# Pairwise layout of the expert output rows in DRAM, with the row tags, copy offsets and the final gather reworked to match

A Trainium2 kernel in raw Bass, reviewed for correctness before it was run.

## The reference

~~~python
import numpy as np
import jax
import jax.numpy as jnp
def _softmax(x, axis=-1):
    return jax.nn.softmax(x, axis=axis)
def _gelu(x):
    return jax.nn.gelu(x, approximate=True)
def _silu(x):
    return jax.nn.silu(x)
def _sigmoid(x):
    return jax.nn.sigmoid(x)
def _layernorm(x, axis=-1, eps=1e-05):
    m = jnp.mean(x, axis=axis, keepdims=True)
    v = jnp.var(x, axis=axis, keepdims=True)
    return (x - m) / jnp.sqrt(v + eps)
def _scatter_add(tgt, idx, src, axis=0):
    return tgt.at[idx].add(src)
def _segment_sum(src, seg, n):
    return jax.ops.segment_sum(src, seg, n)
kernel_name = 'mk_xattn_ffn_d1_seqx_r4_bff9a6'
def setup_inputs(seed: int=0):
    np.random.seed(seed)
    _w = jnp.asarray
    def _rec_inputs():
        import jax
        import jax.numpy as jnp
        _rk = jax.random.key(seed)
        x = -0.0002928 + 1 * jax.random.normal(jax.random.fold_in(_rk, 1), (8, 112, 256), jnp.float32)
        _lenS = 112 - jax.random.randint(jax.random.fold_in(_rk, 7), (8,), 0, max(1, 112 // 4) + 1, jnp.int32)
        _lenS2 = 375 - jax.random.randint(jax.random.fold_in(_rk, 8), (8,), 0, max(1, 375 // 4) + 1, jnp.int32)
        _ctx_1024P = jax.random.normal(jax.random.fold_in(_rk, 11), (8, 16, 256), jnp.float32)
        _ctx_1024c = jax.random.dirichlet(jax.random.fold_in(_rk, 511), 0.3 * jnp.ones((16,), jnp.float32), (8, 375))
        _ctx_1024t = jnp.einsum('bsk,bkd->bsd', _ctx_1024c, _ctx_1024P)
        _ctx_1024t = _ctx_1024t * jax.lax.rsqrt(jnp.mean(jnp.square(_ctx_1024t)) + 1e-12) * 0.953939
        ctx_1024 = -1.39393e-06 + 0.999914 * (_ctx_1024t + 0.3 * jax.random.normal(jax.random.fold_in(_rk, 611), (8, 375, 256), jnp.float32))
        _validS = jnp.arange(112)[None, :] < _lenS[:, None]
        _validS2 = jnp.arange(375)[None, :] < _lenS2[:, None]
        _causal = jnp.tril(jnp.ones((112, 112), dtype=bool))
        mask_Bx1xSxS2_ff0 = jnp.where(jnp.ones((8, 1, 112, 375), dtype=bool), 0.0, -1000000000.0).astype(jnp.float32)
        return (x, ctx_1024, mask_Bx1xSxS2_ff0)
    x, ctx_1024, mask_Bx1xSxS2_ff0 = _rec_inputs()
    def _L0_xattn_setup():
        import jax, jax.numpy as jnp
        import numpy as np
        HIDDEN = 256
        HEADS = 16
        N, T1, T2 = (2, 512, 512)
        def _split_heads(x):
            n, t, e = x.shape
            return x.reshape(n, t, HEADS, e // HEADS).transpose(0, 2, 1, 3)
        key = jax.random.key(seed)
        k1, k2, k3, k4 = jax.random.split(key, 4)
        q = jax.random.normal(k1, (N, T1, HIDDEN), dtype=jnp.float32)
        encoder_k = jax.random.normal(k2, (N, T2, HIDDEN), dtype=jnp.float32)
        encoder_v = jax.random.normal(k3, (N, T2, HIDDEN), dtype=jnp.float32)
        encoder_attention_mask = jnp.zeros((N, 1, T2, T2), dtype=jnp.float32)
        wo_w = jax.random.normal(k4, (HIDDEN, HIDDEN), dtype=jnp.float32) * (1.0 / np.sqrt(HIDDEN))
        wo_b = jnp.zeros((HIDDEN,), dtype=jnp.float32)
        return {'q': q, 'encoder_k': encoder_k, 'encoder_v': encoder_v, 'encoder_attention_mask': encoder_attention_mask, 'wo_w': wo_w, 'wo_b': wo_b}
    _L0_xattn_all = _L0_xattn_setup()
    _L0_xattn_in = {k: v for k, v in _L0_xattn_all.items() if k in ('wo_w', 'wo_b')}
    del _L0_xattn_all
    def _L0_ffn_setup():
        import jax, jax.numpy as jnp
        import numpy as np
        DIM = 256
        INTER = 128
        E = 32
        TOPK = 4
        GROUPS = 8
        TOPK_GROUPS = 4
        SHARED_INTER = 2 * INTER
        ROUTE_SCALE = 1.0
        B, S = (8, 1024)
        def _gate(xf, gw, gb):
            T = xf.shape[0]
            scores = jax.nn.softmax((xf @ gw + gb).astype(jnp.float32), axis=-1)
            original_scores = scores
            scores_g = scores.reshape(T, GROUPS, E // GROUPS)
            group_scores = jnp.sum(jax.lax.top_k(scores_g, 2)[0], axis=-1)
            gidx = jax.lax.top_k(group_scores, TOPK_GROUPS)[1]
            keep = jnp.zeros((T, GROUPS), bool).at[jnp.arange(T)[:, None], gidx].set(True)
            masked = jnp.where(keep[:, :, None], scores_g, -jnp.inf).reshape(T, E)
            indices = jax.lax.top_k(masked, TOPK)[1]
            weights = jnp.take_along_axis(original_scores, indices, axis=1) * ROUTE_SCALE
            return (weights.astype(xf.dtype), indices)
        key = jax.random.key(seed)
        ks = jax.random.split(key, 16)
        def xav(k, shape):
            fan_in, fan_out = (shape[-2], shape[-1])
            lim = np.sqrt(6.0 / (fan_in + fan_out))
            return jax.random.uniform(k, shape, jnp.float32, -lim, lim)
        return {'x': jax.random.normal(ks[0], (B, S, DIM), jnp.float32), 'gw': xav(ks[1], (DIM, E)), 'gb': jnp.zeros((E,), jnp.float32), 'w1': xav(ks[2], (E, DIM, INTER)), 'b1': jnp.zeros((E, INTER), jnp.float32), 'w3': xav(ks[3], (E, DIM, INTER)), 'b3': jnp.zeros((E, INTER), jnp.float32), 'w2': xav(ks[4], (E, INTER, DIM)), 'b2': jnp.zeros((E, DIM), jnp.float32), 'sw1': xav(ks[5], (DIM, SHARED_INTER)), 'sb1': jnp.zeros((SHARED_INTER,), jnp.float32), 'sw3': xav(ks[6], (DIM, SHARED_INTER)), 'sb3': jnp.zeros((SHARED_INTER,), jnp.float32), 'sw2': xav(ks[7], (SHARED_INTER, DIM)), 'sb2': jnp.zeros((DIM,), jnp.float32)}
    _L0_ffn_all = _L0_ffn_setup()
    _L0_ffn_in = {k: v for k, v in _L0_ffn_all.items() if k in ('gw', 'gb', 'w1', 'b1', 'w3', 'b3', 'w2', 'b2', 'sw1', 'sb1', 'sw3', 'sb3', 'sw2', 'sb2')}
    del _L0_ffn_all
    return {'x': x, 'ctx_1024': ctx_1024, 'mask_Bx1xSxS2_ff0': mask_Bx1xSxS2_ff0, 'L0_xattn_wo_w': _L0_xattn_in['wo_w'], 'L0_xattn_wo_b': _L0_xattn_in['wo_b'], 'L0_ffn_gw': _L0_ffn_in['gw'], 'L0_ffn_gb': _L0_ffn_in['gb'], 'L0_ffn_w1': _L0_ffn_in['w1'], 'L0_ffn_b1': _L0_ffn_in['b1'], 'L0_ffn_w3': _L0_ffn_in['w3'], 'L0_ffn_b3': _L0_ffn_in['b3'], 'L0_ffn_w2': _L0_ffn_in['w2'], 'L0_ffn_b2': _L0_ffn_in['b2'], 'L0_ffn_sw1': _L0_ffn_in['sw1'], 'L0_ffn_sb1': _L0_ffn_in['sb1'], 'L0_ffn_sw3': _L0_ffn_in['sw3'], 'L0_ffn_sb3': _L0_ffn_in['sb3'], 'L0_ffn_sw2': _L0_ffn_in['sw2'], 'L0_ffn_sb2': _L0_ffn_in['sb2']}
def reference(x, ctx_1024, mask_Bx1xSxS2_ff0, L0_xattn_wo_w, L0_xattn_wo_b, L0_ffn_gw, L0_ffn_gb, L0_ffn_w1, L0_ffn_b1, L0_ffn_w3, L0_ffn_b3, L0_ffn_w2, L0_ffn_b2, L0_ffn_sw1, L0_ffn_sb1, L0_ffn_sw3, L0_ffn_sb3, L0_ffn_sw2, L0_ffn_sb2):
    import jax
    import jax.numpy as jnp
    def _L0_xattn_ref(q, encoder_k, encoder_v, encoder_attention_mask, wo_w, wo_b):
        import jax, jax.numpy as jnp
        import numpy as np
        HIDDEN = 256
        HEADS = 16
        N, T1, T2 = (2, 512, 512)
        def _split_heads(x):
            n, t, e = x.shape
            return x.reshape(n, t, HEADS, e // HEADS).transpose(0, 2, 1, 3)
        qh = _split_heads(q)
        kh = _split_heads(encoder_k)
        vh = _split_heads(encoder_v)
        scores = jnp.einsum('bhqd,bhkd->bhqk', qh, kh) + encoder_attention_mask
        weights = jax.nn.softmax(scores, axis=-1)
        ctx = jnp.einsum('bhqk,bhkd->bhqd', weights, vh)
        ctx = ctx.transpose(0, 2, 1, 3).reshape(q.shape[0], q.shape[1], -1)
        return jax.nn.relu(ctx @ wo_w.T + wo_b)
    def _L0_ffn_ref(x, gw, gb, w1, b1, w3, b3, w2, b2, sw1, sb1, sw3, sb3, sw2, sb2):
        import jax, jax.numpy as jnp
        import numpy as np
        DIM = 256
        INTER = 128
        E = 32
        TOPK = 4
        GROUPS = 8
        TOPK_GROUPS = 4
        SHARED_INTER = 2 * INTER
        ROUTE_SCALE = 1.0
        B, S = (8, 1024)
        def _gate(xf, gw, gb):
            T = xf.shape[0]
            scores = jax.nn.softmax((xf @ gw + gb).astype(jnp.float32), axis=-1)
            original_scores = scores
            scores_g = scores.reshape(T, GROUPS, E // GROUPS)
            group_scores = jnp.sum(jax.lax.top_k(scores_g, 2)[0], axis=-1)
            gidx = jax.lax.top_k(group_scores, TOPK_GROUPS)[1]
            keep = jnp.zeros((T, GROUPS), bool).at[jnp.arange(T)[:, None], gidx].set(True)
            masked = jnp.where(keep[:, :, None], scores_g, -jnp.inf).reshape(T, E)
            indices = jax.lax.top_k(masked, TOPK)[1]
            weights = jnp.take_along_axis(original_scores, indices, axis=1) * ROUTE_SCALE
            return (weights.astype(xf.dtype), indices)
        shape = x.shape
        xf = x.reshape(-1, DIM)
        T = xf.shape[0]
        weights, indices = _gate(xf, gw, gb)
        cw = jnp.zeros((T, E), xf.dtype).at[jnp.arange(T)[:, None], indices].add(weights)
        def body(y, p):
            w1e, b1e, w3e, b3e, w2e, b2e, we = p
            h = jax.nn.silu(xf @ w1e + b1e) * (xf @ w3e + b3e)
            return (y + we[:, None] * (h @ w2e + b2e), None)
        y0 = jnp.zeros_like(xf)
        y, _ = jax.lax.scan(body, y0, (w1, b1, w3, b3, w2, b2, cw.T))
        z = jax.nn.silu(xf @ sw1 + sb1) * (xf @ sw3 + sb3) @ sw2 + sb2
        return (y + z).reshape(shape)
    x = x + _L0_xattn_ref(_layernorm(x, axis=-1), ctx_1024, ctx_1024, mask_Bx1xSxS2_ff0, L0_xattn_wo_w, L0_xattn_wo_b)
    x = x + _L0_ffn_ref(_layernorm(x, axis=-1), L0_ffn_gw, L0_ffn_gb, L0_ffn_w1, L0_ffn_b1, L0_ffn_w3, L0_ffn_b3, L0_ffn_w2, L0_ffn_b2, L0_ffn_sw1, L0_ffn_sb1, L0_ffn_sw3, L0_ffn_sb3, L0_ffn_sw2, L0_ffn_sb2)
    return x
_drawn_inputs = setup_inputs
def setup_inputs(seed=0):
    import zlib
    import numpy as np
    out = dict(_drawn_inputs(seed))
    spreads = {'L0_xattn_wo_b': (0.0, 0.1),
     'L0_ffn_gb': (0.0, 0.328),
     'L0_ffn_b1': (0.0, 0.587),
     'L0_ffn_b3': (0.0, 0.608),
     'L0_ffn_b2': (0.0, 0.354),
     'L0_ffn_sb1': (0.0, 0.1),
     'L0_ffn_sb3': (0.0, 0.1),
     'L0_ffn_sb2': (0.0, 0.1)}
    factors = {}
    for name, (base, spread) in spreads.items():
        noise = np.random.default_rng([zlib.crc32(name.encode()), seed]).standard_normal(out[name].shape)
        drawn = base * np.exp(spread * noise) if base else spread * noise
        out[name] = jnp.asarray(drawn.astype(out[name].dtype))
    for name, factor in factors.items():
        out[name] = (out[name] * factor).astype(out[name].dtype)
    return out
~~~

## The kernel before

This version passed the check below.

Parts that the change does not touch are left out, as marked.

~~~python
from contextlib import ExitStack
import concourse.bass as bass
from concourse import mybir
ALU = mybir.AluOpType
ACT = mybir.ActivationFunctionType
AX = mybir.AxisListType
F32 = mybir.dt.float32
F32R = mybir.dt.float32r
U32 = mybir.dt.uint32
I32 = mybir.dt.int32
P = 128
BANK = 512
HEADS = 16
TOPK = 4
KEEP_GROUPS = 4
GROUPS = 8
EPS = 1e-5
BIG = 3.0e38
def xattn_moe_kernel(nc, x, ctx, mask, wo_w, wo_b, gw, gb, w1, b1, w3, b3, w2, b2,
                     sw1, sb1, sw3, sb3, sw2, sb2, out):
    B, S, D = x.shape
    SK = ctx.shape[1]
    SKE = SK + SK % 2
    KT = 3
    KP = SK // KT
    DH = D // HEADS
    DK = D // P
    E, _, INTER = w1.shape
    VC = 32
    NSH = sw1.shape[1] // INTER
    NE = E + NSH
    GE = E // GROUPS
    T = B * S
    NCH = 2
    CB = B // NCH
    CT = CB * S
    assert KP * KT == SK and INTER == P and DK == 2 and DH == 16 and NSH == 2 and CT <= BANK and B % 2 == 0
    HPQ = 4
    QPB = HEADS // HPQ
    NQ = B * QPB
    RING = 2 * HPQ
    WARM = 6
    POOL_HEADS, ACT_HEADS = (0, 1, 2), (3,)
    def ring_units():
        units = [("k0", 0), ("q", 0), ("k1", 0)]
        for p in range(NQ + 1):
            if p:
                units += [("prob", HPQ * (p - 1) + j) for j in range(HPQ)]
            units += closing(p)
        return units + [("ctxT", B - 1)]
    def closing(p):
        b, r = p // QPB, p % QPB
        if p < NQ and r < 3 and b + 1 < B:
            return [(("k0", "k1", "q")[r], b + 1)]
        if p < NQ and r == 3 and b:
            return [("ctxT", b - 1)]
        return []
    UNIT = {u: n for n, u in enumerate(ring_units())}
    PART = P
    NBLK = -(-((TOPK * T + E * (PART - 1)) // PART) * PART // P)
    NWORD = -(-NBLK * P // (4 * PART))
    LIM = -(-T // PART)
    SHARES = (4, 2, 2, 2)
    STEP = 32
    N_ZERO = -(-NBLK // 4)
    DR = D + 8
    TAG = D + TOPK
    xs = nc.dram_tensor("expert_rows", (NBLK * P, DR), F32, kind="Internal").ap()
    ys = nc.dram_tensor("expert_out", (TOPK * T + NBLK * P, D), F32, kind="Internal").ap()
    with ExitStack() as st:
        def sb(name, shape, dt=F32):
            return st.enter_context(nc.sbuf_tensor(name, shape, dt))
        def sem(name):
            return st.enter_context(nc.semaphore(name))
        ps = st.enter_context(nc.psum_tensor("ps", [P, 8, BANK], F32))
        ident = sb("ident", [P, P])
        normed = sb("normed", [S, B, DR])
        x2 = sb("x2", [S, B, D])
        gw_sb = sb("gw_sb", [P, DK, E])
        gb_sb = sb("gb_sb", [S, E])
        b1T = sb("b1T", [P, NE])
# ... lines 82 to 138 left out
        xs_zero = sem("xs_zero")
        places = sem("places")
        tags_ok = sem("tags_ok")
        empty_ok = sem("empty_ok")
        shared_in = sem("shared_in")
        weights_in = sem("weights_in")
        S_BANK, T_BANK, SUM_BANK, AUX_BANK = 0, HPQ, HPQ + 2, HPQ + 3
        LOGITS = SUM_BANK
# ... lines 147 to 151 left out
        def attention(block, sba):
# ... lines 153 to 173 left out
            def _(sp):
# ... lines 175 to 188 left out
                sp.dma_start(wo_raw[:], wo_w.rearrange("(t p) d -> p t d", p=P)).then_inc(wo_in, 16)
                sp.dma_start(wob[:], wo_b.rearrange("(o d) -> o d", o=1).to_broadcast([S, D])).then_inc(const_in, 16)
                sp.dma_start(gw_sb[:], gw.rearrange("(t p) e -> p t e", p=P)).then_inc(const_in, 16)
                sp.dma_start(gb_sb[:], gb.rearrange("(o d) -> o d", o=1).to_broadcast([S, E])).then_inc(const_in, 16)
                sp.wait_ge(b2_zero, 1)
                sp.dma_start(b2a[0:E, :], b2).then_inc(const_in, 16)
# ... lines 195 to 217 left out
                for b in range(2, B):
                    sp.wait_ge(ring_full, UNIT["k1", b - 2] + 1)
                    sp.wait_ge(values_ok, b - 1)
                    load_context(b)
                    sp.wait_ge(masked, HEADS * (b - 1))
                    load_mask(b)
                    load_weights(b - 2)
                    for n in range(N_ZERO * (b - 2) // (B - 2), N_ZERO * (b - 1) // (B - 2)):
                        clear_rows(n)
            @block.gpsimd
            def _(pool):
                pool.memset(ident[:], 0.0).then_inc(ident_zero, 1)
                pool.wait_ge(ident_zero, 1)
                pool.affine_select(out=ident[:], in_=ident[:], compare_op=ALU.not_equal, fill=1.0, base=0,
                                   pattern=[[-1, P]], channel_multiplier=1).then_inc(ident_ok, 1)
                pool.memset(b2a[:], 0.0).then_inc(b2_zero, 1)
                pool.memset(zero[:], 0.0).then_inc(zero_ok, 1)
                pool.iota(slot_i[:], [[P, NBLK]], base=0, channel_multiplier=1).then_inc(places, 1)
                pool.iota(tag_i[:], [[S, B]], base=0, channel_multiplier=1).then_inc(places, 1)
                pool.memset(normed[:, :, D:DR], 0.0).then_inc(places, 1)
                pool.memset(empty[:], -1.0).then_inc(empty_ok, 1)
                pool.wait_ge(places, 3)
                pool.tensor_copy(slot[:], slot_i[:]).then_inc(places, 1)
                pool.tensor_copy(normed[:, :, TAG], tag_i[:]).then_inc(tags_ok, 1)
                pool.wait_ge(places, 4)
                pool.wait_ge(empty_ok, 1)
                pool.tensor_copy(empty[:, :, 0], slot[:]).then_inc(empty_ok, 1)
                pool.tensor_scalar(empty[:, :, TOPK], slot[:], float(TOPK * T), None, ALU.add).then_inc(empty_ok, 1)
                pool.memset(vaug[:], 0.0).then_inc(values_zero, 1)
                pool.wait_ge(values_zero, 1)
                pool.memset(vaug[:, :, :, :, DH:DH + 1].rearrange("p a t h c -> p (a t h) c"), 1.0).then_inc(ones_ok, 1)
                pool.wait_ge(ones_ok, 1)
                def values(b):
                    pool.wait_ge(ctx_in[b % 2], 16 * (b // 2 + 1))
                    if b >= 2:
                        pool.wait_ge(valued, QPB * (b - 1))
                    pool.tensor_copy(vaug[:, b % 2, :, :, 0:DH],
                                     ctx_sb[:, b % 2].rearrange("p t (h c) -> p t h c", c=DH)).then_inc(values_ok, 1)
                for p in range(NQ):
                    for j in POOL_HEADS:
                        n = HPQ * p + j
                        pool.wait_ge(masked, n + 1)
                        pool.tensor_scalar(z[:, n % RING, :], z[:, n % RING, :], -1.0, zmax[:, n % RING:n % RING + 1],
                                           ALU.mult, ALU.add).then_inc(by_pool, 1)
                    if p == 0:
                        values(0)
# ... lines 264 to 266 left out
            def _(pe):
                def warm(n, bank=SUM_BANK):
                    for _ in range(n):
                        nc.tensor.matmul(ps[:, bank, :].rearrange("p (r c) -> p r c", c=P), ident[:],
                                         ident[:].unsqueeze(1).to_broadcast([P, BANK // P, P]), start=True, stop=True)
                def bank_of(unit):
                    n = UNIT[unit]
# ... lines 274 to 297 left out
                def turn_prob(n):
                    bank = bank_of(("prob", n))
                    p, j = n // HPQ, n % HPQ
                    if j in POOL_HEADS:
                        pe.wait_ge(by_pool, len(POOL_HEADS) * p + POOL_HEADS.index(j) + 1)
                    else:
                        pe.wait_ge(by_act, len(ACT_HEADS) * p + ACT_HEADS.index(j) + 1)
                    for c in range(KT):
                        ins = nc.tensor.transpose(bank[0:KP, c * S:(c + 1) * S], z[:, n % RING, c * KP:(c + 1) * KP],
# ... lines 307 to 316 left out
                def score(p):
# ... lines 318 to 324 left out
                    for j in range(HPQ):
                        rows = slice(32 * j, 32 * j + 32)
                        nc.tensor.matmul(ps[0:S, S_BANK + j, 0:SK], qT[rows, b % 2, g // 2, g % 2, :],
                                         kT[rows, b % 2, g // 2, :], start=True, stop=True).then_inc(scores, 1)
                def value(p):
                    b, g = p // QPB, p % QPB
# ... lines 331 to 479 left out
            def _(dve):
# ... lines 481 to 485 left out
                def variances(lo, hi):
                    for b in range(lo, hi):
                        ins = nc.vector.bn_aggr(mv[:, b, :], stats[:, b, :])
                    then_wait(ins)
                    nc.vector.tensor_scalar(veps[:, lo:hi], mv[:, lo:hi, 1], EPS, None, ALU.add).then_inc(var_ok, 1)
                def inverses(lo, hi, turn):
                    dve.wait_ge(std_ok, turn)
                    then_wait(nc.vector.reciprocal(rstd[:, lo:hi], std[:, lo:hi]))
                def normalise(b, src, done):
                    nc.vector.tensor_scalar(normed[:, b, 0:D], src[:, b, :], mv[:, b, 0:1], rstd[:, b:b + 1],
                                            ALU.subtract, ALU.mult).then_inc(done, 1)
                def mask_and_max(p):
                    b = p // QPB
# ... lines 499 to 507 left out
                def divide(b):
# ... lines 509 to 511 left out
                    for t in range(DK):
                        nc.vector.tensor_tensor(
                            att[:, t * P:(t + 1) * P].rearrange("s (j e c) -> s e j c", e=2, c=DH),
                            ps[0:S, AUX_BANK, 2 * t * P:2 * (t + 1) * P].rearrange("s (e j c) -> s e j c", e=2, c=VC)[:, :, :, 0:DH],
                            rsum[:, 8 * t:8 * t + 8].rearrange("s (e j) -> s e j", e=2).unsqueeze(3).to_broadcast([S, 2, 4, DH]),
                            ALU.mult).then_inc(att_ok, 1)
                def residual(b):
                    if b == 0:
# ... lines 520 to 522 left out
                    dve.wait_ge(prj_ok, b + 1)
                    then_wait(nc.vector.scalar_tensor_tensor(x2[:, b, :], prj[:], 0.0, x_sb[:, b, :], ALU.max, ALU.add))
                    then_wait(nc.vector.bn_stats(stats[:, b, :], x2[:, b, :]))
                dve.wait_ge(ident_ok, 1)
                for par in range(2):
# ... lines 528 to 561 left out
                for b in range(B - 1):
                    normalise(b, x2, xn_ok)
                residual(B - 1)
                variances(B - 1, B)
                inverses(B - 1, B, 4)
                normalise(B - 1, x2, xn_ok)
        gate_step = dve_step2
        scale_in = sem("scale_in")
# ... lines 570 to 590 left out
        xg_in = [sem(f"xg_in{q}") for q in range(4)]
        xg_turned = sem("xg_turned")
        xgT_ok = sem("xgT_ok")
        up_done = sem("up_done")
        biased = sem("biased")
        silued = sem("silued")
        h_ok = sem("h_ok")
        h_turned = sem("h_turned")
        hT_ok = sem("hT_ok")
        down_done = sem("down_done")
        y_ok = sem("y_ok")
        marks_in = sem("marks_in")
        to_ok = sem("to_ok")
        y_sent = [sem(f"y_sent{q}") for q in range(4)]
        gates_ok = sem("gates_ok")
        diag_ok = sem("diag_ok")
        added = sem("added")
        moved = sem("moved")
        rows_in = [[sem(f"rows_in{r}_{c}") for c in range(SHARES[r])] for r in range(TOPK)]
        summed = sem("summed")
        out_sent = sem("out_sent")
        def experts(block, sbe):
            b13 = sbe("b13", [P, E, 2 * INTER])
            ones = sbe("ones", [S, P], F32R)
            earlier = sbe("earlier", [S, S], F32R)
            lg = sbe("lg", [S, B, E])
            lmax = sbe("lmax", [S, B])
            ex = sbe("ex", [S, B, E])
            esum = sbe("esum", [S, B])
            sc = sbe("sc", [S, B, E])
            pmax = sbe("pmax", [S, B * GROUPS, 2])
            pmin = sbe("pmin", [S, B * GROUPS, 2])
            top1 = sbe("top1", [S, B * GROUPS])
            lowm = sbe("lowm", [S, B * GROUPS])
            highm = sbe("highm", [S, B * GROUPS])
            top2 = sbe("top2", [S, B * GROUPS])
            gs = sbe("gs", [S, B, GROUPS])
# ... lines 628 to 638 left out
            cw = sbe("cw", [S, B, NE])
            count1 = sbe("count1", [P, 4 * NWORD])
            copies = sbe("copies", [P, TOPK])
            full = sbe("full", [P, LIM])
            over = sbe("over", [P, E, LIM])
# ... lines 644 to 649 left out
            slots = sbe("slots", [S, B, TOPK], U32)
            gate = sbe("gate", [S, B, TOPK])
            passed = sbe("passed", [4 * NWORD, E])
            owner = sbe("owner", [4 * NWORD, 1])
# ... lines 654 to 666 left out
            BY_DVE, BY_PE = range(0, B // 2), range(B // 2, B)
            diag = xf[0:S].rearrange("p k c -> p (k c)").rearrange("p (n s) -> p n s", s=S)
            y_sb = hs[:].rearrange("p t c -> p (t c)")[:, 0:4 * D].rearrange("p (q d) -> p q d", d=D)
            hT = hs[:].rearrange("p t c -> p (t c)")[:, 4 * D:4 * (D + P)].rearrange("p (q d) -> p q d", d=P)
            rows = b13[0:S]
            ones1 = above[:].rearrange("s b e -> s (b e)")[:, 0:P]
            earlier1 = above[:].rearrange("s b e -> s (b e)")[:, P:P + S]
# ... lines 674 to 677 left out
            MARKS_AT, TO_AT = 6, 5
            GATES_AT = 10
            DIAG_AT = GATES_AT + 3 * TOPK + 1
# ... lines 681 to 684 left out
                    return range(j + 1, j + 3)
                return range(j + 2, min(j + 3, NBLK))
            T_BANKS, U_BANKS, H_BANK, Y_BANKS = (4, 5), (6, 7), 0, (2, 3)
            @block.sync
            def _(sp):
                sp.dma_start(b13[:, :, 0:INTER], b1.rearrange("(o e) i -> o e i", o=1).to_broadcast([P, E, INTER])).then_inc(scale_in, 16)
                sp.dma_start(b13[:, :, INTER:2 * INTER], b3.rearrange("(o e) i -> o e i", o=1).to_broadcast([P, E, INTER])).then_inc(scale_in, 16)
                def load(j):
                    if j >= 4:
                        sp.wait_ge(xg_turned, j - 3)
                    sp.dma_start(xg[:, j % 4, :], xs[P * j:P * (j + 1), 0:D]).then_inc(xg_in[j % 4], 16)
                sp.wait_ge(hs_ok, 2 * NSH)
                for j in range(NBLK):
                    if j < TOPK:
                        sp.wait_ge(scattered[TOPK - 1 - j], 16 * B)
                    load(j)
                    if j == MARKS_AT:
                        sp.dma_start(marks[:], xs.rearrange("(j p) d -> p j d", p=P)[:, :, D:DR]).then_inc(marks_in, 16)
                for r in reversed(range(TOPK)):
                    for q in range(4):
                        sp.wait_ge(y_sent[q], 16 * len(range(q, NBLK - r, 4)))
                    wide = B // SHARES[r]
                    for c in range(SHARES[r]):
                        sp.dma_start(rows[:, r * B + c * wide:r * B + (c + 1) * wide, :],
                                     ys[r * T + c * wide * S:r * T + (c + 1) * wide * S, :].rearrange("(b s) d -> s b d", s=S)
                                     ).then_inc(rows_in[r][c], 16)
                for b in range(B):
                    if b in BY_DVE:
                        sp.wait_ge(summed, (TOPK - 1) * len(BY_DVE) + b + 1)
                    else:
                        sp.wait_ge(moved, b - BY_PE.start + 1)
                    sp.dma_start(out[b], x2[:, b, :]).then_inc(out_sent, 16)
                sp.wait_ge(out_sent, 16 * B)
            @block.gpsimd
            def _(pool):
                pool.memset(restart[:], 1.0).then_inc(const_ok, 1)
                pool.memset(restart_g[:], 1.0).then_inc(const_ok, 1)
                pool.memset(cw[:], 1.0).then_inc(const_ok, 1)
                pool.memset(ones1[:], 1.0).then_inc(ones_ok2, 1)
                pool.wait_ge(const_ok, 3)
                pool.memset(restart[:, :, 0:1], 0.0).then_inc(const_ok, 1)
                pool.memset(restart_g[:, :, 0:1], 0.0).then_inc(const_ok, 1)
                pool.wait_ge(ones_ok2, 1)
                pool.affine_select(out=earlier1[:], in_=ones1[:, 0:S], compare_op=ALU.is_gt, fill=0.0, base=0,
                                   pattern=[[1, S]], channel_multiplier=-1).then_inc(ones_ok2, 1)
                pool.tensor_copy(ones[:], ones1[:]).then_inc(ones_ok2, 1)
                pool.wait_ge(ones_ok2, 3)
                pool.tensor_copy(earlier[:], earlier1[:]).then_inc(ones_ok2, 1)
                pool.wait_ge(slots_ok, 2)
                pool.wait_ge(xs_zero, 16 * (N_ZERO + 1))
                for r in reversed(range(TOPK)):
                    for b in range(B):
                        pool.indirect_dma_start(xs, bass.IndirectOffsetOnAxis(ap=slots[:, b, r:r + 1], axis=0),
                                                normed[:, b, :], None).then_inc(scattered[r], 16)
                pool.wait_ge(to_ok, 1)
                for j in range(NBLK):
                    pool.wait_ge(y_ok, j + 1)
                    pool.indirect_dma_start(ys, bass.IndirectOffsetOnAxis(ap=to[:, j:j + 1], axis=0),
                                            y_sb[:, j % 4, :], None).then_inc(y_sent[j % 4], 16)
            @block.tensor
            def _(pe):
# ... lines 746 to 768 left out
                for b in range(B - 1):
                    ins = nc.tensor.matmul(ps[0:S, 5, (b + 1) * E:B * E].rearrange("s (b e) -> s b e", e=E), ones[:, 0:S],
                                           sel[:, b:b + 1, :].to_broadcast([S, B - 1 - b, E]), start=False,
                                           stop=True, skip_group_check=True)
                ins.then_inc(ranked, 1)
# ... lines 774 to 784 left out
                for b in range(B):
# ... lines 786 to 790 left out
                    for t in range(NSH):
                        nc.tensor.matmul(zb, hs[:, t, toks], sw2s[:, t, :], start=(t == 0), stop=False)
                    if b % CB == 0:
                        pe.wait_ge(cwT_ok, b // CB + 1)
                    nc.tensor.matmul(zb, cwT[:, toks], b2a[:], start=False, stop=True).then_inc(shared_done, 1)
                def turn_rows(j):
                    pe.wait_ge(xg_in[j % 4], 16 * (j // 4 + 1))
# ... lines 798 to 835 left out
                        down(j - 2)
                    for n in next_rows(j):
                        turn_rows(n)
                    if j >= 2 and j != TOPK - 2:
                        down(j - 2)
                def fill(n):
                    for _ in range(n):
                        nc.tensor.matmul(ps[:, H_BANK, :].rearrange("p (r c) -> p r c", c=P), ident[:],
                                         ident[:].unsqueeze(1).to_broadcast([P, BANK // P, P]), start=True, stop=True)
                pe.wait_ge(hT_ok, NBLK)
                pe.wait_ge(xgT_ok, NBLK)
                pe.wait_ge(biased, NBLK)
                pe.wait_ge(diag_ok, len(BY_PE) * TOPK)
                for b in BY_PE:
                    nc.tensor.matmul(ps[0:S, b, 0:D], ident[0:S, 0:S], x2[:, b, :], start=True, stop=False)
                fill(3)
                for r in reversed(range(TOPK)):
                    for b in BY_PE:
                        pe.wait_ge(rows_in[r][b * SHARES[r] // B], 16)
                        nc.tensor.matmul(ps[0:S, b, 0:D], diag[:, (b - BY_PE.start) * TOPK + r, :],
                                         rows[:, r * B + b, :], start=False, stop=(r == 0)).then_inc(added, 1)
                    if r > 0:
                        fill(1)
            @block.scalar
            def _(act):
                act.wait_ge(xT_full, 5)
                nc.scalar.copy(xf[:, :, (B - 1) * S:B * S], ps[:, 5, 0:DK * S].rearrange("p (k s) -> p k s", k=DK)).then_inc(xf_by_act, 1)
                act.wait_ge(lmax_ok, 1)
                nc.scalar.activation(ex[:], lg[:], ACT.Exp).then_inc(probs_ok, 1)
                for u in range(2 * NSH):
                    act.wait_ge(h1_full, u + 1)
                    if u >= 2:
                        act.wait_ge(hs_ok, u - 1)
                    nc.scalar.activation(sil[:, u % 2, :], ps[:, 2 * (u % 2), 0:CT], ACT.Silu,
                                         bias=b1T[:, u // NCH:u // NCH + 1]).then_inc(silu_ok, 1)
                for c in range(NCH):
                    act.wait_ge(cw_turned, c + 1)
                    nc.scalar.copy(cwT[:, c * CT:(c + 1) * CT], ps[0:NE, (4, 7)[c], 0:CT]).then_inc(cwT_ok, 1)
                def copy_rows(j):
                    act.wait_ge(xg_turned, j + 1)
                    nc.scalar.copy(xgT[:, j % 4].rearrange("p k s -> p (k s)"), ps[:, T_BANKS[j % 2], 0:D]).then_inc(xgT_ok, 1)
                def turn_weights(n):
                    act.wait_ge(gates_ok, n % TOPK + 1)
                    nc.scalar.activation(diag[:, n, :], ident[0:S, 0:S], ACT.Copy,
                                         scale=gate[:, BY_PE.start + n // TOPK, n % TOPK:n % TOPK + 1]).then_inc(diag_ok, 1)
                def silu(j):
                    act.wait_ge(biased, j + 1)
                    nc.scalar.activation(sg[:, j % 2, :], hb[:, j % 2, 0:INTER], ACT.Silu).then_inc(silued, 1)
                copy_rows(0)
                for j in range(NBLK + 1):
# ... lines 886 to 892 left out
                    if TOPK - 1 <= j < NBLK:
                        silu(j)
                    if DIAG_AT <= j < DIAG_AT + len(BY_PE) * TOPK:
                        turn_weights(j - DIAG_AT)
                for b in BY_PE:
                    act.wait_ge(added, len(BY_PE) * (TOPK - 1) + b - BY_PE.start + 1)
                    nc.scalar.copy(x2[:, b, :], ps[0:S, b, 0:D]).then_inc(moved, 1)
            @block.vector
            def _(dve):
# ... lines 902 to 906 left out
                TT = nc.vector.tensor_tensor
                def over_e(ap, shape):
                    return ap.unsqueeze(2).to_broadcast(shape)
                def shared_h(u):
                    t, c = u // NCH, u % NCH
                    dve.wait_ge(h3_full, u + 1)
                    dve.wait_ge(silu_ok, u + 1)
                    nc.vector.scalar_tensor_tensor(hs[:, t, c * CT:(c + 1) * CT], ps[:, 2 * (u % 2) + 1, 0:CT], b3T[:, t:t + 1],
                                                   sil[:, u % 2, :], ALU.add, ALU.mult).then_inc(hs_ok, 1)
                for f in range(4):
                    nc.vector.memset(places5[:, f:f + 1], float(E ** f))
                chained(nc.vector.memset(over[:, 0:4 * NWORD // LIM + 1, :], 1.0))
                apart = mine[:].rearrange("s b e -> s (b e)")[0:4 * NWORD, 0:4 * NWORD].rearrange("p (n f) -> p n f", f=4)
                chained(TT(apart, ident[0:4 * NWORD, 0:4 * NWORD].rearrange("p (n f) -> p n f", f=4),
                           places5[0:4 * NWORD].unsqueeze(1).to_broadcast([4 * NWORD, NWORD, 4]), ALU.mult))
                chained(nc.vector.tensor_reduce(pack[:], apart, AX.X, ALU.add))
                unit = over[:].rearrange("p e l -> p (e l)")[:, 0:4 * NWORD]
                chained(nc.vector.tensor_tensor_scan(count1[:], unit, unit, 0.0, ALU.mult, ALU.add))
                chained(nc.vector.tensor_scalar(copies[:], count1[:, 0:TOPK], -1.0, float(T), ALU.add, ALU.mult))
                chained(nc.vector.tensor_scalar(full[:], count1[:, 0:LIM], -1.0, float(PART), ALU.add, ALU.mult))
                dve.wait_ge(logits_ok, 1)
                chained(TT(lg[:], ps[0:S, LOGITS, 0:B * E].rearrange("s (b e) -> s b e", e=E),
                           gb_sb[:].unsqueeze(1).to_broadcast([S, B, E]), ALU.add))
                chained(nc.vector.tensor_reduce(lmax[:], lg[:], AX.X, ALU.max))
                TT(lg[:], lg[:], over_e(lmax[:], [S, B, E]), ALU.subtract).then_inc(lmax_ok, 1)
                dve.wait_ge(probs_ok, 1)
                chained(nc.vector.tensor_reduce(esum[:], ex[:], AX.X, ALU.add))
                chained(nc.vector.reciprocal(lmax[:], esum[:]))
                chained(TT(sc[:], ex[:], over_e(lmax[:], [S, B, E]), ALU.mult))
                four = sc[:].rearrange("s b (g f) -> s (b g) f", f=GE)
                TT(pmax[:], four[:, :, 0:2], four[:, :, 2:4], ALU.max)
                chained(TT(pmin[:], four[:, :, 0:2], four[:, :, 2:4], ALU.min))
                TT(top1[:], pmax[:, :, 0], pmax[:, :, 1], ALU.max)
                TT(lowm[:], pmax[:, :, 0], pmax[:, :, 1], ALU.min)
                chained(TT(highm[:], pmin[:, :, 0], pmin[:, :, 1], ALU.max))
                chained(TT(top2[:], lowm[:], highm[:], ALU.max))
                chained(TT(gs[:].rearrange("s b g -> s (b g)"), top1[:], top2[:], ALU.add))
                def choose(chosen, values, width, count, starts):
                    for b in range(B):
                        ins = nc.vector.max(best[:, b, :], values[:, b, :])
                    chained(ins)
                    lim = best[:, :, count - 1:count].to_broadcast([S, B, width])
                    ab, eq, pf = above[:, :, 0:width], equal[:, :, 0:width], prefix
                    if width != E:
# ... lines 951 to 956 left out
                    chained(nc.vector.tensor_tensor_scan(pf, starts[:].rearrange("s b w -> s (b w)"),
                                                         eq.rearrange("s b w -> s (b w)"), 0.0, ALU.mult, ALU.add))
                    pf3 = pf.rearrange("s (b w) -> s b w", w=width)
                    chained(TT(pf3, pf3, over_e(n_above[:], [S, B, width]), ALU.add))
                    chained(nc.vector.scalar_tensor_tensor(eq, pf3, float(count), eq, ALU.is_le, ALU.mult))
                    chosen_by = TT(chosen, ab, eq, ALU.add)
                    return chosen_by
                dve.wait_ge(const_ok, 5)
                dve.wait_ge(ones_ok2, 4)
                chained(choose(keep[:], gs[:], GROUPS, KEEP_GROUPS, restart_g))
                chained(nc.vector.tensor_scalar(keepm[:], keep[:], -1.0, None, ALU.add))
                k4 = keep[:].rearrange("s b g -> s (b g)").unsqueeze(2).to_broadcast([S, B * GROUPS, GE])
                km4 = keepm[:].rearrange("s b g -> s (b g)").unsqueeze(2).to_broadcast([S, B * GROUPS, GE])
                m4 = msc[:].rearrange("s b (g f) -> s (b g) f", f=GE)
                chained(TT(m4, four, k4, ALU.mult))
                chained(TT(m4, m4, km4, ALU.add))
                choose(sel[:], msc[:], E, TOPK, restart).then_inc(sel_ok, 1)
                dve.wait_ge(sel_ok, 1)
                TT(cw[:, :, 0:E], sc[:], sel[:].bitcast(F32), ALU.mult).then_inc(cw_ok, 1)
                shared_h(0)
                shared_h(1)
                dve.wait_ge(counted, 1)
                chained(TT(over[:], ps[:, 6, 0:E].unsqueeze(2).to_broadcast([P, E, LIM]),
                           full[:].unsqueeze(1).to_broadcast([P, E, LIM]), ALU.is_gt))
                chained(nc.vector.tensor_reduce(blocks[:], over[:], AX.X, ALU.add))
                chained(nc.vector.memset(base1[:], 1.0))
                chained(nc.vector.tensor_tensor_scan(ends[:], base1[:], blocks[:], 0.0, ALU.mult, ALU.add))
                chained(nc.vector.tensor_scalar(free[:], ends[:, E - 1:E], -1.0, float(NBLK), ALU.mult, ALU.add))
                chained(nc.vector.tensor_scalar(ends[:], ends[:], free[:], None, ALU.add))
                chained(TT(blocks[:], ends[:], blocks[:], ALU.subtract))
                chained(nc.vector.tensor_scalar(base1[:], blocks[:], float(PART), 1.0, ALU.mult, ALU.add))
                chained(TT(key[:], ps[0:S, 5, 0:B * E].rearrange("s (b e) -> s b e", e=E),
                           base1[0:S].unsqueeze(1).to_broadcast([S, B, E]), ALU.add))
                chained(TT(key[:], key[:], sel[:].bitcast(F32), ALU.mult))
                for b in range(B):
                    ins = nc.vector.max(best[:, b, :], key[:, b, :])
                chained(ins)
                nc.vector.tensor_scalar(slots[:], best[:, :, 0:TOPK], -1.0, None, ALU.add).then_inc(slots_ok, 1)
                nc.vector.tensor_scalar(normed[:, :, D:D + TOPK], best[:, :, 0:TOPK], -1.0, None, ALU.add).then_inc(slots_ok, 1)
                chained(nc.vector.tensor_scalar(passed[:], ends[0:4 * NWORD], slot[0:4 * NWORD, 0:1], None, ALU.is_le))
                chained(nc.vector.tensor_reduce(owner[:], passed[:], AX.X, ALU.add))
                nc.vector.tensor_scalar(owner[:], owner[:], float(E - 1), None, ALU.min).then_inc(owner_ok, 1)
                shared_h(2)
                shared_h(3)
# ... lines 1001 to 1004 left out
                for b in range(B):
                    dve.wait_ge(shared_done, 2 * (b // 2) + 2)
                    TT(x2[:, b, :], ps[0:S, b // 2, (b % 2) * D:(b % 2 + 1) * D], x2[:, b, :], ALU.add).then_inc(acc_ok, 1)
                def copy_y(j):
                    dve.wait_ge(down_done, j + 1)
                    if j >= 4:
                        dve.wait_ge(y_sent[j % 4], 16 * (j // 4))
                    nc.vector.tensor_copy(y_sb[:, j % 4, :], ps[:, Y_BANKS[j % 2], 0:D]).then_inc(y_ok, 1)
                def weigh_copies(n):
                    r = n // 3
                    if n % 3 == 0:
                        chained(TT(mine[:], key[:], best[:, :, r:r + 1].to_broadcast([S, B, E]), ALU.is_equal))
                    elif n % 3 == 1:
                        chained(TT(mine[:], mine[:], cw[:, :, 0:E], ALU.mult))
                    else:
                        nc.vector.tensor_reduce(gate[:, :, r], mine[:], AX.X, ALU.add).then_inc(gates_ok, 1)
                def results_go():
                    dve.wait_ge(marks_in, 16)
                    chained(TT(own_copy[:], marks[:, :, 0:TOPK], over_e(slot[:], [P, NBLK, TOPK]), ALU.is_equal))
                    chained(TT(own_copy[:], own_copy[:], copies[:].unsqueeze(1).to_broadcast([P, NBLK, TOPK]), ALU.mult))
                    chained(nc.vector.tensor_reduce(copy_no[:], own_copy[:], AX.X, ALU.add))
                    TT(to[:], copy_no[:], marks[:, :, TOPK], ALU.add).then_inc(to_ok, 1)
                dve.wait_ge(scale_in, 16 * 2)
                for j in range(NBLK + 3):
                    if j == TO_AT:
                        results_go()
                    if GATES_AT <= j < GATES_AT + 3 * TOPK:
                        weigh_copies(j - GATES_AT)
                    if j < NBLK:
                        dve.wait_ge(up_done, j + 1)
                        TT(hb[:, j % 2, :], ps[:, U_BANKS[j % 2], 0:2 * INTER],
                           b13[:, bass.ds(owner_of(words, j), 1), :].rearrange("p o c -> p (o c)"), ALU.add).then_inc(biased, 1)
                    if j >= 3:
                        copy_y(j - 3)
                    if j < NBLK:
                        dve.wait_ge(silued, j + 1)
                        TT(hh[:, j % 2, :], hb[:, j % 2, INTER:2 * INTER], sg[:, j % 2, :], ALU.mult).then_inc(h_ok, 1)
                dve.wait_ge(acc_ok, B)
                dve.wait_ge(gates_ok, TOPK)
                for n, r in enumerate(reversed(range(TOPK))):
                    for b in BY_DVE:
                        dve.wait_ge(rows_in[r][b * SHARES[r] // B], 16)
                        if n:
                            dve.wait_ge(summed, (n - 1) * len(BY_DVE) + b + 1)
                        nc.vector.scalar_tensor_tensor(x2[:, b, :], rows[:, r * B + b, :], gate[:, b, r:r + 1],
                                                       x2[:, b, :], ALU.mult, ALU.add).then_inc(summed, 1)
        with ExitStack() as own_tiles:
            attention(own_tiles.enter_context(nc.Block()), lambda n, s, d=F32: own_tiles.enter_context(nc.sbuf_tensor(n, s, d)))
        with ExitStack() as own_tiles:
            experts(own_tiles.enter_context(nc.Block()), lambda n, s, d=F32: own_tiles.enter_context(nc.sbuf_tensor(n, s, d)))
_INS = ["x", "ctx_1024", "mask_Bx1xSxS2_ff0", "L0_xattn_wo_w", "L0_xattn_wo_b", "L0_ffn_gw", "L0_ffn_gb",
        "L0_ffn_w1", "L0_ffn_b1", "L0_ffn_w3", "L0_ffn_b3", "L0_ffn_w2", "L0_ffn_b2", "L0_ffn_sw1",
        "L0_ffn_sb1", "L0_ffn_sw3", "L0_ffn_sb3", "L0_ffn_sw2", "L0_ffn_sb2"]
def kernel(**inputs):
    import numpy as _np
    import concourse.bacc as _bacc
    from concourse import mybir as _mybir
    from concourse.bass_utils import run_bass_kernel_spmd as _run
    nc = _bacc.Bacc("TRN2", target_bir_lowering=False, num_devices=1)
    arrays, args = {}, []
    for name in _INS:
        a = _np.ascontiguousarray(inputs[name])
        arrays[f"in_{name}"] = a
        args.append(nc.dram_tensor(f"in_{name}", a.shape, _mybir.dt.from_np(a.dtype), kind="ExternalInput").ap())
    shape = inputs["x"].shape
    args.append(nc.dram_tensor("out_x", shape, _mybir.dt.float32, kind="ExternalOutput").ap())
# ... lines 1071 to 1074 left out
~~~

## The change

The two copies of a token that belong to one half of its top four are now stored side by side in `ys`, at row `2*(h*T + t) + c` with `r = 2*h + c`. The final gather then moves 2 KiB contiguous runs instead of 1 KiB ones and needs six DMAs instead of ten. The token tag becomes `2*t`, the per-copy offsets become 0, 1, 2T and 2T+1, and the readers of `rows` index the paired order. The semaphores of the gather are now per half and share.

~~~diff
--- before.py
+++ after.py
@@ -59,9 +59,9 @@
     PART = P
     NBLK = -(-((TOPK * T + E * (PART - 1)) // PART) * PART // P)
     NWORD = -(-NBLK * P // (4 * PART))
     LIM = -(-T // PART)
-    SHARES = (4, 2, 2, 2)
+    SHARES = (4, 2)
     STEP = 32
     N_ZERO = -(-NBLK // 4)
     DR = D + 8
     TAG = D + TOPK
@@ -232,9 +232,9 @@
                                    pattern=[[-1, P]], channel_multiplier=1).then_inc(ident_ok, 1)
                 pool.memset(b2a[:], 0.0).then_inc(b2_zero, 1)
                 pool.memset(zero[:], 0.0).then_inc(zero_ok, 1)
                 pool.iota(slot_i[:], [[P, NBLK]], base=0, channel_multiplier=1).then_inc(places, 1)
-                pool.iota(tag_i[:], [[S, B]], base=0, channel_multiplier=1).then_inc(places, 1)
+                pool.iota(tag_i[:], [[2 * S, B]], base=0, channel_multiplier=2).then_inc(places, 1)
                 pool.memset(normed[:, :, D:DR], 0.0).then_inc(places, 1)
                 pool.memset(empty[:], -1.0).then_inc(empty_ok, 1)
                 pool.wait_ge(places, 3)
                 pool.tensor_copy(slot[:], slot_i[:]).then_inc(places, 1)
@@ -605,9 +605,9 @@
         gates_ok = sem("gates_ok")
         diag_ok = sem("diag_ok")
         added = sem("added")
         moved = sem("moved")
-        rows_in = [[sem(f"rows_in{r}_{c}") for c in range(SHARES[r])] for r in range(TOPK)]
+        rows_in = [[sem(f"rows_in{h}_{c}") for c in range(SHARES[h])] for h in range(2)]
         summed = sem("summed")
         out_sent = sem("out_sent")
         def experts(block, sbe):
             b13 = sbe("b13", [P, E, 2 * INTER])
@@ -699,16 +699,16 @@
                         sp.wait_ge(scattered[TOPK - 1 - j], 16 * B)
                     load(j)
                     if j == MARKS_AT:
                         sp.dma_start(marks[:], xs.rearrange("(j p) d -> p j d", p=P)[:, :, D:DR]).then_inc(marks_in, 16)
-                for r in reversed(range(TOPK)):
+                for h in reversed(range(2)):
                     for q in range(4):
-                        sp.wait_ge(y_sent[q], 16 * len(range(q, NBLK - r, 4)))
-                    wide = B // SHARES[r]
-                    for c in range(SHARES[r]):
-                        sp.dma_start(rows[:, r * B + c * wide:r * B + (c + 1) * wide, :],
-                                     ys[r * T + c * wide * S:r * T + (c + 1) * wide * S, :].rearrange("(b s) d -> s b d", s=S)
-                                     ).then_inc(rows_in[r][c], 16)
+                        sp.wait_ge(y_sent[q], 16 * len(range(q, NBLK - 2 * h, 4)))
+                    wide = B // SHARES[h]
+                    for c in range(SHARES[h]):
+                        sp.dma_start(rows[:, 2 * (h * B + c * wide):2 * (h * B + (c + 1) * wide), :].rearrange("s (b c) d -> s b (c d)", c=2),
+                                     ys[2 * (h * T + c * wide * S):2 * (h * T + (c + 1) * wide * S), :].rearrange("(b s c) d -> s b (c d)", s=S, c=2)
+                                     ).then_inc(rows_in[h][c], 16)
                 for b in range(B):
                     if b in BY_DVE:
                         sp.wait_ge(summed, (TOPK - 1) * len(BY_DVE) + b + 1)
                     else:
@@ -850,11 +850,11 @@
                     nc.tensor.matmul(ps[0:S, b, 0:D], ident[0:S, 0:S], x2[:, b, :], start=True, stop=False)
                 fill(3)
                 for r in reversed(range(TOPK)):
                     for b in BY_PE:
-                        pe.wait_ge(rows_in[r][b * SHARES[r] // B], 16)
+                        pe.wait_ge(rows_in[r // 2][b * SHARES[r // 2] // B], 16)
                         nc.tensor.matmul(ps[0:S, b, 0:D], diag[:, (b - BY_PE.start) * TOPK + r, :],
-                                         rows[:, r * B + b, :], start=False, stop=(r == 0)).then_inc(added, 1)
+                                         rows[:, 2 * (r // 2 * B + b) + r % 2, :], start=False, stop=(r == 0)).then_inc(added, 1)
                     if r > 0:
                         fill(1)
             @block.scalar
             def _(act):
@@ -921,9 +921,12 @@
                            places5[0:4 * NWORD].unsqueeze(1).to_broadcast([4 * NWORD, NWORD, 4]), ALU.mult))
                 chained(nc.vector.tensor_reduce(pack[:], apart, AX.X, ALU.add))
                 unit = over[:].rearrange("p e l -> p (e l)")[:, 0:4 * NWORD]
                 chained(nc.vector.tensor_tensor_scan(count1[:], unit, unit, 0.0, ALU.mult, ALU.add))
-                chained(nc.vector.tensor_scalar(copies[:], count1[:, 0:TOPK], -1.0, float(T), ALU.add, ALU.mult))
+                pairs = copies[:].rearrange("p (r c) -> p r c", c=2)
+                chained(nc.vector.tensor_scalar(pairs, count1[:, 0:2].unsqueeze(2).to_broadcast([P, 2, 2]), -1.0,
+                                                float(2 * T), ALU.add, ALU.mult))
+                chained(nc.vector.tensor_scalar(pairs[:, :, 1], pairs[:, :, 1], 1.0, None, ALU.add))
                 chained(nc.vector.tensor_scalar(full[:], count1[:, 0:LIM], -1.0, float(PART), ALU.add, ALU.mult))
                 dve.wait_ge(logits_ok, 1)
                 chained(TT(lg[:], ps[0:S, LOGITS, 0:B * E].rearrange("s (b e) -> s b e", e=E),
                            gb_sb[:].unsqueeze(1).to_broadcast([S, B, E]), ALU.add))
@@ -1042,12 +1045,12 @@
                 dve.wait_ge(acc_ok, B)
                 dve.wait_ge(gates_ok, TOPK)
                 for n, r in enumerate(reversed(range(TOPK))):
                     for b in BY_DVE:
-                        dve.wait_ge(rows_in[r][b * SHARES[r] // B], 16)
+                        dve.wait_ge(rows_in[r // 2][b * SHARES[r // 2] // B], 16)
                         if n:
                             dve.wait_ge(summed, (n - 1) * len(BY_DVE) + b + 1)
-                        nc.vector.scalar_tensor_tensor(x2[:, b, :], rows[:, r * B + b, :], gate[:, b, r:r + 1],
+                        nc.vector.scalar_tensor_tensor(x2[:, b, :], rows[:, 2 * (r // 2 * B + b) + r % 2, :], gate[:, b, r:r + 1],
                                                        x2[:, b, :], ALU.mult, ALU.add).then_inc(summed, 1)
         with ExitStack() as own_tiles:
             attention(own_tiles.enter_context(nc.Block()), lambda n, s, d=F32: own_tiles.enter_context(nc.sbuf_tensor(n, s, d)))
         with ExitStack() as own_tiles:
~~~

## The check

The check is the build for the chip, then a run in the instruction-level simulator with its race detector on. The run must end, and the outputs must be finite and agree with the reference within bounds. The ways it can end:

A. it passes
B. a data race: two accesses to the same memory (SBUF, PSUM or DRAM) that nothing orders, a PSUM bank conflict among them
C. a semaphore race: a wait that different increments can meet, or an increment or clear that is not ordered with a wait and can change what the wait sees
D. deadlock or hang: instructions wait on each other for ever, whether the build finds the cycle, the simulator stops, or the run times out
E. NaN or inf turns up in an output or on the way
F. wrong values: finite, but they differ from the reference by more than the check allows
G. a read of memory that was never written or still holds another tile's data, or an access out of bounds
H. the build refuses the kernel: no space, an operand or instruction that the hardware rules do not allow, or a check of the builder such as low-precision accumulation
I. the chip stops the program with an error

## The review, before the run

**Constants.** T = 896, NBLK = 59, TOPK = 4, B = 8, S = 112, D = 256.

**Scatter index.**
- The `tag_i` iota gives 2·112·b + 2·s = 2t. It is copied to `normed[:, :, TAG]` and travels through `xs` into `marks[:, :, TOPK]`.
- `count1[:, 0:2]` holds 1 and 2, so the first new `tensor_scalar` writes (0, 0, 1792, 1792). The second adds 1 at c = 1, giving (0, 1, 1792, 1793).
- Both writes are wrapped in `chained`, so the in-place second one waits for the first.
- `to` = 2t + copies[r] peaks at 1790 + 1793 = 3583 = TOPK·T − 1. Every row of the first 3584 is hit exactly once, so the gather reads no unwritten byte.
- Empty rows keep `slot + TOPK*T`. Their first mark equals their slot and copies[0] is still 0. The largest is 3584 + 7551 = 11135, inside 11136 rows.
- All of these integers are exact in fp32.

**Gather shapes.**
- The source `"(b s c) d -> s b (c d)"` has strides 512, 57344 and 1. Merging c with d is legal because c steps D.
- The destination `"s (b c) d -> s b (c d)"` is contiguous within a partition. Both sides are [112, wide, 512].
- Token b·S + s, copy c, lands in `rows[s, 2*(h*B + b) + c]`. PE and DVE read exactly `2 * (r // 2 * B + b) + r % 2`. The largest index is 31, and `b13` has 32 entries.
- Split and merge in one `rearrange` already occurs in `four`.

**`rows_in`.** Each semaphore gets one DMA of 16.
- For h = 0, wide = 2 and the readers use b·4//8.
- For h = 1, wide = 4 and they use b·2//8.
- Both match the sending loop, and no visible line still indexes `SHARES` or `rows_in` by r.

**`ys` read against scatters still in flight.** This is the place that deserves the least trust.
- `best` is descending, so copy r has r later experts, each holding at least one block. Blocks are shifted to end at NBLK by `free`.
- Copy r therefore lies in block 58 − r or earlier. The pair h = 1 needs blocks through 56, and `NBLK - 2 * h` = 57 waits for 0..56.
- Blocks 57 and 58 can carry only copies 0 and 1 or empties. Those go to rows below 2T or from 4T upward, while h = 1 reads rows 2T..4T.
- The pair h = 0 waits for all 59 blocks. Taking the bound from the smaller r of the pair is the correct choice.
- Reading while later scatters run was already present in the earlier version.

**`y_sent` counts.**
- For h = 1 the waits are 15, 14, 14, 14 times 16. For h = 0 they are 15, 15, 15, 14 times 16.
- Block 57 cannot increment `y_sent[1]` early. `copy_y(57)` first waits for 16·14 on it, so no mixed increments meet a wait.

**`rows` aliases `b13`.**
- The last bias read is at j = 58. `copy_y(56)` runs at j = 59, later in the DVE stream.
- The first gather waits for block 56's send. The earlier version waited only for block 55, whose copy follows that bias read within j = 58, so ordering is stronger now.

**Progress.** The SP waits depend on `y_sent` alone. The block loop does not depend on `rows`, so no cycle is added. The counts of `added`, `summed` and `moved` are unchanged.

**PSUM and numerics.** Banks, start/stop flags and the order of the r sums stay the same: 3, 2, 1, 0 on both engines. Gate column r still pairs with copy r.

**Build.** The broadcast input and the stride-2 output are ordinary fp32 SBUF patterns. The iota step of 224 is small, and fewer semaphores are used. The DMAs have three dimensions with 2 KiB runs.

**Remaining doubt.** The hidden lines might use the tag or `copies` in the old meaning, or count DVE steps absolutely. Nothing visible suggests it.

Chances: A 94%, B 2%, C 0.5%, D 0.5%, E 0.3%, F 1.2%, G 0.5%, H 0.9%, I 0.1%.

Forecast: A.

## The result

The version passed the check. It also gave the right result on a Trainium2 chip.

## Which parts matter

Each of these was run through the same check:

- the change without its part at lines 703 to 710 (from `for r in reversed(range(TOPK)):`) of the kernel before: was refused by the build ("IndexError: tuple index out of range /   line 1074, in kernel: xattn_moe_kernel(nc, *args) /   line 1057, in xattn_moe_kernel: experts(own_tiles.enter_context(nc.Block()), lambda n, s, d=F32: own_tiles.enter_context(nc.sbuf_tensor(n, s, d)))")
- the change without its part at lines 854 to 856 (from `pe.wait_ge(rows_in[r][b * SHARES[r] // B], 16)`) of the kernel before: was refused by the build ("IndexError: list index out of range /   line 1074, in kernel: xattn_moe_kernel(nc, *args) /   line 1057, in xattn_moe_kernel: experts(own_tiles.enter_context(nc.Block()), lambda n, s, d=F32: own_tiles.enter_context(nc.sbuf_tensor(n, s, d)))")

## Why

**The write index.** A copy's row in `ys` must equal the row the gather reads for it. The tag is now `pattern=[[2 * S, B]]` with `channel_multiplier=2`, which gives 2t. The two new `tensor_scalar` lines turn counts 1 and 2 into (0, 0, 1792, 1792) and then (0, 1, 1792, 1793). With T = 896, `to` covers 0 to 3583, and each row is hit once.

The three pieces stand or fall together. If the tag stayed t, half 0 would fill only rows 0 to 896, and the gather would read up to row 1791. Without the added 1, both copies of a pair would land on the even row and the odd rows would stay unwritten. Both slips would build (both not run).

**Empty slots.** Their first mark equals their own slot, so they pick `copies[0]`. It is 0 under the old and the new formula, so `slot + TOPK*T` still sends them to row 3584 or above, at most 11135 of 11136.

**The read layout.** The gather places token b·S + s, copy c, at `rows[s, 2*(h*B + b) + c]`. Both readers index `2 * (r // 2 * B + b) + r % 2`. The semaphore index `b * SHARES[r // 2] // B` matches the sender's `wide` of 2 for h = 0 and 4 for h = 1. Each semaphore receives one DMA of 16.

**When the gather may start.** `best` is in descending order, and `free` shifts the blocks so that they end at NBLK = 59. Copy r has r later experts with at least one block each, so it lies in block 58 − r or earlier. Half 1 holds copies 2 and 3, so it needs blocks 0 to 56. The line `range(q, NBLK - 2 * h, 4)` gives 15, 14, 14 and 14 completions, which is 57 blocks.

Taking the bound from copy 3 (`NBLK - 3`) would omit block 56 and could read a copy 2 row before it landed (not run). The scatters of blocks 57 and 58 may still be in flight, but they write only half 0 rows or rows from 3584 upward.

**No mixed counts on `y_sent`.** `copy_y` waits for `16 * (j // 4)` before it refills a buffer. Hence at most one scatter per semaphore is in flight, which is the rule the Trainium skill's page "DMA: Bandwidth & Descriptors" gives for DMA semaphores.

**`rows` over `b13`.** The last bias read is at j = 58. The first gather waits for block 56, whose `copy_y(56)` is issued at j = 59 on the same engine.

**What the runs settle.** The full change passed and was right on a chip. Keeping the old gather gave "IndexError: tuple index out of range", since `SHARES[r]` starts at r = 3 of a two-entry tuple. Keeping the old tensor-engine reader gave "IndexError: list index out of range" from `rows_in[r]` in the same way. Both show that the parts must change together. Neither reached the simulator, so they say nothing about values or ordering. The tag, the offsets and the vector reader were not left out in any run shown, and no timing is shown.

## On a chip

The code lets the half 1 gather overlap the scatters of blocks 57 and 58, and the Trainium skill's page "DMA: Bandwidth & Descriptors" says nothing orders DMAs across the 16 engines, so only the disjoint rows and the full completion counts protect the read. The chip run gave the right result, which supports this for the inputs used; other routings rest on the block argument in the code, and whether the longer runs save time is not shown.

## The review in hindsight

The forecast of A was right. The deciding step was the block bound: "Copy r therefore lies in block 58 − r or earlier", checked against 57 completions, together with the observation that blocks 57 and 58 write outside rows 2T to 4T. It also worked the scatter index out to 3583, and it compared the destination of the gather with both readers rather than one.

The statement "no visible line still indexes `SHARES` or `rows_in` by r" is the point that the two partial runs bear on: a remaining use in either place stopped the build with an IndexError. The remaining doubt about the lines left out was stated openly and kept small, and the pass closed it for this check. No real flaw stands out.

## What to carry to other kernels

When a DRAM layout between a scatter and a gather changes, work out the address on both sides for a general element, and confirm that every row the gather reads is written exactly once. When several transfers merge into one, take the wait bound from the member that can finish last, and check that writes still in flight fall outside the rows being read. An index list that shrinks with the change makes a forgotten reader fail at build time where that reader indexes past the new end, as in both partial runs here; a wrong offset has no such guard and has to be checked with numbers.
